# A change to a kernel

A Trainium2 kernel in Tile for eight cores. Each change is traced through the code before it is run; then its result is given, and at the end why.

## The inputs

From the reference program:

~~~python
kernel_name = 'mk_early_fusion_d1_tok_img1024_r4_a6e3a4'
~~~

The reference program's inputs, by name, type and shape, before any split over the cores:

~~~text
x: bfloat16 [32, 3, 96, 96]
txt: bfloat16 [32, 77, 256]
L0_tok_W: bfloat16 [256, 768]
L0_tok_b: bfloat16 [256]
L0_tok_cls_token: bfloat16 [1, 1, 256]
L0_tok_pos_enc: bfloat16 [1, 37, 256]
L0_attn_Wq: bfloat16 [256, 1024]
L0_attn_Wk: bfloat16 [256, 1024]
L0_attn_Wv: bfloat16 [256, 1024]
L0_attn_Wo: bfloat16 [1024, 256]
L0_ffn_router_w: bfloat16 [256, 8]
L0_ffn_router_b: bfloat16 [8]
L0_ffn_w1: bfloat16 [8, 256, 1024]
L0_ffn_b1: bfloat16 [8, 1024]
L0_ffn_w2: bfloat16 [8, 1024, 256]
L0_ffn_b2: bfloat16 [8, 256]
~~~

## The kernel

This version passes the check below.

~~~python
from concourse import mybir
import concourse.bass as bass
from concourse.libnrt import get_dma_mask_from_physical, logical_to_physical_core_id
A = mybir.ActivationFunctionType
ALU = mybir.AluOpType
AX = mybir.AxisListType
BF = mybir.dt.bfloat16
F16 = mybir.dt.float16
F32 = mybir.dt.float32
I32 = mybir.dt.int32
S = 114
NB = 4
D = 256
NE = 8
CAP = 570
SL = 128
SHIFT = 64
NEG = -1e30
def input_shard_spec():
    return {}
def kernel(tc, ins, outs):
    nc = tc.nc
    out = outs[0]
    PS = bass.MemoryType.PSUM
    groups = [list(range(8))]
    with tc.tile_pool(name="wt", bufs=1) as wp, tc.tile_pool(name="work", bufs=2) as kp:
        pools = [None]
        early = tc.tile_pool(name="early", bufs=1)
        fp = early.__enter__()
        def psum(shape, dt, tag):
            return pools[0].tile(shape, dt, tag=tag, name=tag, bufs=2)
        front = tc.tile_pool(name="psa", bufs=2, space=PS)
        pools[0] = front.__enter__()
        wtok = fp.tile([128, 2, 768], BF, name="wtok")
        nc.scalar.dma_start(out=wtok[:], in_=ins["L0_tok_W"].rearrange("(k p) f -> p k f", p=128))
        pid = nc.sync.partition_id()
        X = ins["x"].rearrange("b ch (nh p) w -> ch b p nh w", p=16)
        xs = fp.tile([48, NB, 6, 96], BF, name="xs")
        def load_x(eng, reg, j):
            for ch in range(3):
                eng.dma_start(
                    out=xs[ch * 16 : ch * 16 + 16, j],
                    in_=X[ch, bass.ds(reg + 8 * j, 1)].rearrange("o p n w -> (o p) n w"),
                )
        base = fp.tile([S, NB, D], BF, name="base")
        gpid = nc.gpsimd.partition_id()
        T = ins["txt"].rearrange("(j c) t d -> c t j d", c=8)
        pos = ins["L0_tok_pos_enc"].rearrange("o t d -> (o t) d")
        nc.scalar.dma_start(out=base[0:37], in_=pos.unsqueeze(1).to_broadcast([37, NB, D]))
        cb = wp.tile([2, D], BF, name="cb")
        wqk = wp.tile([128, 2, 2, 1024], BF, name="wqk")
        wv = wp.tile([128, 2, 1024], BF, name="wv")
        wo = wp.tile([128, 8, D], BF, name="wo")
        load_x(nc.sync, pid, 0)
        load_x(nc.sync, pid, 1)
        nc.sync.dma_start(out=wqk[:, 0], in_=ins["L0_attn_Wq"].rearrange("(k p) f -> p k f", p=128))
        load_x(nc.sync, pid, 2)
        nc.sync.dma_start(out=wqk[:, 1], in_=ins["L0_attn_Wk"].rearrange("(k p) f -> p k f", p=128))
        load_x(nc.sync, pid, 3)
        nc.sync.dma_start(out=wv[:], in_=ins["L0_attn_Wv"].rearrange("(k p) f -> p k f", p=128))
        nc.sync.dma_start(out=wo[:], in_=ins["L0_attn_Wo"].rearrange("(k p) f -> p k f", p=128))
        rwb = wp.tile([128, 2, NE], BF, name="rwb")
        nc.sync.dma_start(out=rwb[:], in_=ins["L0_ffn_router_w"].rearrange("(k p) e -> p k e", p=128))
        rbb = wp.tile([128, NE], BF, name="rbb")
        nc.sync.dma_start(out=rbb[:], in_=ins["L0_ffn_router_b"][:].unsqueeze(0).to_broadcast([128, NE]))
        b1r = wp.tile([64, 128], BF, name="b1r")
        nc.sync.dma_start(out=b1r[:], in_=ins["L0_ffn_b1"].rearrange("e (h p) -> (e h) p", p=128))
        b2r = wp.tile([128, D], BF, name="b2r")
        w1 = wp.tile([128, NE, 2, 1024], BF, name="w1")
        w2 = wp.tile([128, NE, 8, D], BF, name="w2")
        for e in range(NE):
            nc.sync.dma_start(out=w1[:, e], in_=ins["L0_ffn_w1"][e].rearrange("(k p) h -> p k h", p=128))
            nc.sync.dma_start(out=w2[:, e], in_=ins["L0_ffn_w2"][e].rearrange("(h p) d -> p h d", p=128))
        nc.scalar.preload_act_table_set("natural_log_exp_and_others")
        warm = wp.tile([128, 512], BF, name="warm")
        nc.vector.memset(warm[:], 0.0)
        idb = wp.tile([128, 128], BF, name="idb")
        xp = fp.tile([112, NB, 8, 37], BF, name="xp")
        WT = fp.tile([112, 8, D], BF, name="WT")
        idh = wp.tile([128, 128], F16, name="idh")
        idf = wp.tile([128, 128], F32, name="idf")
        ind = wp.tile([2, S], BF, name="ind")
        epst = wp.tile([128, 1], F32, name="epst")
        twot = wp.tile([128, 1], F32, name="twot")
        U = wp.tile([S, S], BF, name="U")
        ones = wp.tile([128, 128], BF, name="ones")
        xnT = wp.tile([128, 2, NB, 128], F16, name="xnT")
        oT = wp.tile([128, 8, NB, 128], F16, name="oT")
        qk = [wp.tile([128, 2, 2, 128], F16, name=f"qk{i}") for i in range(3)]
        pr = [wp.tile([S, 2, 2, 128], F16, name=f"pr{i}") for i in range(4)]
        v = wp.tile([S, NB, 16, 65], F16, name="v")
        gvT = wp.tile([128, NB, 128], F16, name="gvT")
        nc.vector.memset(WT[32:64], 0.0)
        nc.vector.memset(xp[32:64], 0.0)
        nc.vector.memset(xp[0:48, :, :, 0:1], 0.0)
        nc.vector.memset(xp[64:112, :, :, 0:1], 0.0)
        nc.vector.memset(epst[:], 1e-5)
        nc.vector.memset(twot[:], 2.0)
        with tc.manual_schedule(engines={mybir.EngineType.Pool}):
            nc.gpsimd.memset(b2r[:], 0.0)
            nc.gpsimd.memset(idb[:], 1.0)
            nc.gpsimd.affine_select(out=idb[:], in_=idb[:], pattern=[[-1, 128]], compare_op=ALU.is_equal, fill=0.0, base=0, channel_multiplier=1)
            nc.gpsimd.dma_start(out=base[37:S], in_=T[bass.ds(gpid, 1)].rearrange("o t j d -> (o t) j d"))
            nc.gpsimd.dma_start(out=cb[0:1], in_=ins["L0_tok_cls_token"].rearrange("a b d -> (a b) d"))
            nc.gpsimd.dma_start(out=cb[1:2], in_=ins["L0_tok_b"][:].unsqueeze(0))
            nc.gpsimd.memset(ind[:], 1.0)
            nc.gpsimd.affine_select(out=ind[:], in_=ind[:], pattern=[[-1, S]], compare_op=ALU.is_ge, fill=0.0, base=0, channel_multiplier=36)
            nc.gpsimd.affine_select(out=ind[:], in_=ind[:], pattern=[[1, S]], compare_op=ALU.is_ge, fill=0.0, base=0, channel_multiplier=-1)
            nc.gpsimd.memset(xnT[:, :, :, S:128], 0.0)
            for t in qk + pr:
                nc.gpsimd.memset(t[:, :, :, S:128], 0.0)
            nc.gpsimd.memset(v[:, :, :, 64:65], 1.0)
        nc.vector.tensor_copy(idh[:], idb[:])
        nc.vector.tensor_copy(idf[:], idb[:])
        for i in range(2):
            pwm = psum([128, 512], F32, "sc")
            for q in range(4):
                nc.tensor.matmul(pwm[:], lhsT=warm[:, 0:128], rhs=warm[:], start=True, stop=True)
        nc.sync.dma_start(out=b2r[0:NE], in_=ins["L0_ffn_b2"][:])
        for half in range(2):
            for q in range(4):
                pw = psum([48, 2, D], BF, "mm" if q % 2 else "sc")
                for i in range(2):
                    p2 = half * 8 + q * 2 + i
                    for db in range(2):
                        nc.tensor.transpose(
                            pw[:, i, db * 128 : db * 128 + 128],
                            wtok[:, db].rearrange("p (c e) -> p e c", e=16)[:, p2],
                            idb[:],
                        )
                [nc.vector.tensor_copy, nc.scalar.copy][q % 2](WT[half * SHIFT : half * SHIFT + 48, q * 2 : q * 2 + 2], pw[:])
        r1 = wp.tile([S, NB, D], F32, name="r1")
        mvs = wp.tile([S, 2, NB, 2], F32, name="mvs")
        rss = wp.tile([S, 2, NB], F32, name="rss")
        def ln_stats(src, which, b):
            st = kp.tile([S, 6], F32, name="st", bufs=4)
            nc.vector.bn_stats(st[:], src)
            mv, rs = mvs[:, which, b], rss[:, which, b : b + 1]
            nc.vector.bn_aggr(mv, st[:])
            nc.scalar.activation(rs, mv[:, 1:2], A.Ln, bias=epst[0:S])
            nc.scalar.activation(rs, rs, A.Exp, scale=-0.5)
            return mv, rs
        for b in range(NB):
            for half in range(2):
                cp = nc.vector.tensor_copy(
                    xp[half * SHIFT : half * SHIFT + 48, b, :, 1:37].rearrange("p e (h w) -> p h w e", h=6),
                    xs[:, b].rearrange("p h (w e) -> p h w e", e=16)[:, :, :, half * 8 : half * 8 + 8],
                )
                tc.keep_in_program_order(cp)
        for b in range(NB):
            ph = psum([S, D], F32, "sc")
            nc.tensor.matmul(ph[:], lhsT=idb[0:S, 0:S], rhs=base[:, b], start=True, stop=False)
            for q in range(8):
                nc.tensor.matmul(ph[0:37], lhsT=xp[:, b, q], rhs=WT[:, q], start=False, stop=False)
            nc.tensor.matmul(ph[:], lhsT=ind[:], rhs=cb[:], start=False, stop=True)
            mv, rs = ln_stats(ph[:], 0, b)
            xn = kp.tile([S, D], F16, name="xn")
            nc.vector.tensor_scalar(out=xn[:], in0=ph[:], scalar1=mv[:, 0:1], scalar2=rs, op0=ALU.subtract, op1=ALU.mult)
            rp = kp.tile([S, 1], F32, name="rp")
            nc.vector.tensor_scalar(out=rp[:], in0=rs, scalar1=1.0, scalar2=None, op0=ALU.add)
            nm = kp.tile([S, 1], F32, name="nm")
            nc.vector.scalar_tensor_tensor(out=nm[:], in0=mv[:, 0:1], scalar=-1.0, in1=rs, op0=ALU.mult, op1=ALU.mult)
            pt = psum([128, 2, S], F16, "ao")
            for k in range(2):
                nc.tensor.transpose(pt[:, k], xn[:, k * 128 : k * 128 + 128], idh[0:S, 0:S])
            nc.vector.tensor_copy(xnT[:, :, b, 0:S], pt[:])
            nc.scalar.activation(r1[:, b], ph[:], A.Identity, bias=nm[:], scale=rp[:])
        early.__exit__(None, None, None)
        late = tc.tile_pool(name="late", bufs=1)
        bp = late.__enter__()
        iot = wp.tile([S, SL, 4], F16, name="iot")
        idx = wp.tile([128, 128], F32, name="idx")
        pv8 = wp.tile([128, 8], F32, name="pv8")
        pv = wp.tile([128, 1], F32, name="pv")
        indt = wp.tile([S, NB, 32], BF, name="indt")
        wsel = wp.tile([32, NB, 128], BF, name="wsel")
        prow = wp.tile([32, NB], F32, name="prow")
        rbf = wp.tile([128, NE], F32, name="rbf")
        rwf = wp.tile([128, 2, NE], F32, name="rwf")
        cm = wp.tile([128, NE], F32, name="cm")
        b1T = wp.tile([128, 64], F32, name="b1T")
        idg = bp.tile([S, NE, NB, S + 1], F16, name="idg")
        PT = bp.tile([128, NE, NB, 128], F16, name="PT")
        def late_constants():
            nc.gpsimd.memset(ones[:], 1.0)
            nc.gpsimd.memset(U[:], 1.0)
            nc.gpsimd.affine_select(out=U[:], in_=U[:], pattern=[[1, S]], compare_op=ALU.is_ge, fill=0.0, base=0, channel_multiplier=-1)
            nc.gpsimd.memset(oT[:, :, :, S:128], 0.0)
            nc.gpsimd.memset(gvT[:], 0.0)
            nc.gpsimd.iota(iot[:], pattern=[[1, SL], [0, 4]], base=1, channel_multiplier=0, allow_small_or_imprecise_dtypes=True)
            nc.gpsimd.iota(pv8[:], pattern=[[1, 8]], base=0, channel_multiplier=0, allow_small_or_imprecise_dtypes=True)
            nc.gpsimd.tensor_copy(pv[:], pv8[:, bass.ds(gpid, 1)])
            nc.gpsimd.iota(idx[:].rearrange("p (b q) -> p b q", b=NB), pattern=[[-8, NB], [1, 32]], base=0, channel_multiplier=0, allow_small_or_imprecise_dtypes=True)
            nc.gpsimd.tensor_scalar(out=indt[:].rearrange("p b q -> p (b q)"), in0=idx[0:S], scalar1=pv[0:S], scalar2=None, op0=ALU.is_equal)
            nc.gpsimd.iota(prow[:], pattern=[[-8, NB]], base=0, channel_multiplier=1, allow_small_or_imprecise_dtypes=True)
            nc.gpsimd.tensor_scalar(out=prow[:], in0=prow[:], scalar1=pv[0:32], scalar2=None, op0=ALU.is_lt)
            nc.gpsimd.tensor_copy(wsel[:], prow[:].unsqueeze(2).to_broadcast([32, NB, 128]))
            nc.gpsimd.tensor_copy(rbf[:], rbb[:])
            pcm = psum([128, NE], F32, "ao")
            for k in range(2):
                nc.tensor.matmul(pcm[:], lhsT=ones[:], rhs=rwb[:, k], start=(k == 0), stop=(k == 1))
            nc.scalar.mul(cm[:], pcm[:], -1.0 / 256)
            for k in range(2):
                nc.gpsimd.tensor_tensor(out=rwf[:, k], in0=rwb[:, k], in1=cm[:], op=ALU.add)
            pb = psum([128, 64], BF, "ao")
            nc.tensor.transpose(pb[:], b1r[:], idb[0:64, 0:64])
            nc.scalar.copy(b1T[:], pb[:])
            nc.gpsimd.memset(PT[:, :, :, S:128], 0.0)
        h1 = wp.tile([S, NB, D], F32, name="h1")
        z16 = wp.tile([S, NB, D], F16, name="z16")
        lg = wp.tile([S, NB, NE], F32, name="lg")
        m01 = wp.tile([S, NB, NE], BF, name="m01")
        gate = wp.tile([S, NB, NE], F32, name="gate")
        rcs = wp.tile([S, 16, 4], F32, name="rcs")
        def v_proj(half, n):
            for b in (2 * half, 2 * half + 1):
                pv_ = psum([128, 8, 64], F32, "mm")
                for k in range(2):
                    nc.tensor.matmul(pv_[:], lhsT=xnT[:, k, b], rhs=wv[:, k, n * 512 : n * 512 + 512], start=(k == 0), stop=(k == 1))
                if b % 2:
                    nc.scalar.copy(v[:, b, n * 8 : n * 8 + 8, 0:64], pv_[0:S])
                else:
                    nc.vector.tensor_copy(v[:, b, n * 8 : n * 8 + 8, 0:64], pv_[0:S])
        def head_pair(half, hp):
            it = half * 8 + hp
            b0 = 2 * half
            pq = psum([128, 2, 2, S], F32, "mm")
            for t in range(2):
                for k in range(2):
                    nc.tensor.matmul(pq[:, t], lhsT=wqk[:, t, k, hp * 128 : hp * 128 + 128], rhs=xnT[:, k, b0 : b0 + 2, 0:S], start=(k == 0), stop=(k == 1))
            t = qk[it % 3]
            if it % 2:
                nc.vector.tensor_copy(t[:, :, :, 0:S], pq[:])
            else:
                nc.scalar.copy(t[:, :, :, 0:S], pq[:])
            if hp in (0, 4):
                v_proj(half, hp // 4)
            sc = psum([128, 2, 512], F32, "sc")
            for b in range(2):
                for h in range(2):
                    r = slice(h * 64, h * 64 + 64)
                    nc.tensor.matmul(sc[:, h, b * S : b * S + S], lhsT=t[r, 1, b], rhs=t[r, 0, b, 0:S], start=True, stop=True)
            p = pr[it % 4]
            nc.scalar.activation(p[:, :, :, 0:S], sc[0:S, :, 0 : 2 * S].rearrange("p h (b s) -> p h b s", b=2), A.Exp, scale=0.125, bias=twot[0:S])
            nc.gpsimd.affine_select(
                out=p[:, :, :, 0:S].rearrange("p h b s -> p (h b) s"),
                in_=p[:, :, :, 0:S].rearrange("p h b s -> p (h b) s"),
                pattern=[[0, 4], [1, S]], compare_op=ALU.is_ge, fill=0.0, base=0, channel_multiplier=-1,
            )
            weigh(half, hp, p, psum([128, 512], F32, "ao")[:])
        def weigh(half, hp, p, ao):
            two = lambda ap: ap.rearrange("p o b s -> p (o b) s")
            av = ao[:, 0:260].rearrange("p (h b d) -> p h b d", h=2, b=2)
            for h in range(2):
                for b in range(2):
                    nc.tensor.matmul(av[:, h, b], lhsT=p[:, h, b], rhs=v[:, bass.ds(half * 2 + b, 1), bass.ds(hp * 2 + h, 1)].rearrange("p q o d -> p (q o d)"), start=True, stop=True)
            rc = rcs[:, bass.ds(hp + half * 8, 1)].rearrange("p o g -> p (o g)")
            nc.vector.reciprocal(rc, av[0:S, :, :, 64].rearrange("p h b -> p (h b)"))
            o = kp.tile([S, 2, 2, 64], F16, name="o", bufs=4)
            nc.vector.tensor_tensor(
                out=o[:].rearrange("p b h d -> p h b d"),
                in0=av[0:S, :, :, 0:64],
                in1=rc.rearrange("p (h b) -> p h b", h=2).unsqueeze(3).to_broadcast([S, 2, 2, 64]),
                op=ALU.mult,
            )
            po = ao[:, 384:498].bitcast(F16).rearrange("p (b s) -> p b s", b=2)
            for b in range(2):
                nc.tensor.transpose(po[:, b], o[:, b].rearrange("p h d -> p (h d)"), idh[0:S, 0:S])
            nc.vector.tensor_copy(two(oT[:, bass.ds(hp, 1), bass.ds(half * 2, 2), 0:S]), po)
        def head_pair_true_max(half, hp):
            w = psum([128, 2, 512], F32, "sc")
            pq = w[:, 0, 0 : 4 * S].rearrange("p (t b s) -> p t b s", t=2, b=2)
            for t in range(2):
                for k in range(2):
                    nc.tensor.matmul(pq[:, t], lhsT=wqk[:, t, k, bass.ds(hp * 128, 128)], rhs=xnT[:, k, bass.ds(half * 2, 2), 0:S], start=(k == 0), stop=(k == 1))
            t = qk[0]
            nc.vector.tensor_copy(t[:, :, :, 0:S], pq)
            sc = w[:, 1, 0 : 4 * S].rearrange("p (h b s) -> p h b s", h=2, b=2)
            for b in range(2):
                for h in range(2):
                    r = slice(h * 64, h * 64 + 64)
                    nc.tensor.matmul(sc[:, h, b], lhsT=t[r, 0, b], rhs=t[r, 1, b, 0:S], start=True, stop=True)
            e = kp.tile([S, 4, S], F32, name="exact", bufs=1)
            nc.vector.tensor_copy(e[:], w[0:S, 1, 0 : 4 * S].rearrange("p (g s) -> p g s", g=4))
            nc.gpsimd.affine_select(out=e[:], in_=e[:], pattern=[[0, 4], [-1, S]], compare_op=ALU.is_ge, fill=NEG, base=0, channel_multiplier=1)
            mx = kp.tile([S, 4], F32, name="rowmax", bufs=1)
            nc.vector.tensor_reduce(out=mx[:], in_=e[:], axis=AX.X, op=ALU.max)
            nc.vector.tensor_tensor(out=e[:], in0=e[:], in1=mx[:].unsqueeze(2).to_broadcast([S, 4, S]), op=ALU.subtract)
            wt = kp.tile([S, 4, S], F16, name="weights", bufs=1)
            nc.scalar.activation(wt[:], e[:], A.Exp, scale=0.125)
            w2_ = psum([128, 2, 512], F32, "sc")
            pt = w2_[0:S, 0, 0 : 2 * S].bitcast(F16).rearrange("p (g s) -> p g s", g=4)
            for g in range(4):
                nc.tensor.transpose(pt[:, g], wt[:, g], idh[0:S, 0:S])
            p = pr[0]
            nc.vector.tensor_copy(p[:, :, :, 0:S].rearrange("p h b s -> p (h b) s"), pt)
            weigh(half, hp, p, w2_[:, 1])
        m8 = wp.tile([S, NB, 8], F32, name="m8")
        Pm = bp.tile([S, 2, NB, SL, 4], F16, name="Pm")
        slv = wp.tile([S, NB, NE], F16, name="slv")
        y16 = bp.tile([128, NE, D], F16, name="y16")
        xd = bp.tile([128, 2, NE, SL], F16, name="xd")
        def at(t, b):
            n = len(t.shape)
            letters = "o s e"[: 2 * n - 3]
            return t[:, bass.ds(b, 1)].rearrange("p " + letters + " -> p (" + letters[:3] + ")" + letters[3:])
        mvb = lambda b: at(mvs[:, 1], b)
        rsb = lambda b: rss[:, 1, bass.ds(b, 1)]
        def residual(b, pw):
            for hp in range(8):
                nc.tensor.matmul(pw, lhsT=at(oT[:, hp], b), rhs=wo[:, hp], start=(hp == 0), stop=(hp == 7))
            nc.vector.tensor_tensor(out=at(h1, b), in0=pw[0:S], in1=at(r1, b), op=ALU.add)
        def stats(b):
            st = kp.tile([S, 6], F32, name="st", bufs=4)
            nc.vector.bn_stats(st[:], at(h1, b))
            nc.vector.bn_aggr(mvb(b), st[:])
        def deviation(b):
            nc.scalar.activation(rsb(b), mvb(b)[:, 1:2], A.Ln, bias=epst[0:S])
            nc.scalar.activation(rsb(b), rsb(b), A.Exp, scale=-0.5)
        zt_ = lambda pz: pz[:, 0 : 2 * S].rearrange("p (k s) -> p k s", k=2)
        pl_ = lambda pz: pz[0:S, 256 : 256 + NE]
        ps_ = lambda pz: pz[0:S, 320 : 320 + NE]
        def transposed(b, pz, copy):
            zT = kp.tile([128, 2, S], F32, name="zT")
            src = at(h1, b)
            if not isinstance(b, int):
                fixed = kp.tile([S, D], F32, name="fixed", bufs=1)
                nc.vector.tensor_copy(fixed[:], src)
                src = fixed[:]
            for k in range(2):
                nc.tensor.transpose(zt_(pz)[:, k], src[:, k * 128 : k * 128 + 128], idf[0:S, 0:S])
            copy(zT[:], zt_(pz))
            return zT
        def router(zT, pz):
            for k in range(2):
                nc.tensor.matmul(pl_(pz), lhsT=zT[:, k], rhs=rwf[:, k], start=(k == 0), stop=(k == 1), skip_group_check=True)
        def logits(b, pz):
            nc.vector.scalar_tensor_tensor(out=at(lg, b), in0=pl_(pz), scalar=rsb(b), in1=rbf[0:S], op0=ALU.mult, op1=ALU.add)
        def top(b):
            nc.vector.max(at(m8, b), at(lg, b))
        def chosen(b):
            nc.vector.tensor_scalar(out=at(m01, b), in0=at(lg, b), scalar1=at(m8, b)[:, 1:2], scalar2=None, op0=ALU.is_ge)
        def earlier(src, bs, pz):
            for i in bs:
                nc.tensor.matmul(ps_(pz), lhsT=ones[0:S, 0:S], rhs=src[:, i], start=(i == 0), stop=False, skip_group_check=True)
        def count(b, pz, first=False):
            nc.tensor.matmul(ps_(pz), lhsT=U[:], rhs=at(m01, b), start=first, stop=True, skip_group_check=True)
        def slot(b, pz):
            nc.vector.tensor_tensor(out=at(slv, b), in0=ps_(pz), in1=at(m01, b), op=ALU.mult)
        def onehot(b, g):
            nc.vector.tensor_tensor(out=at(Pm[:, g], b), in0=iot[:], in1=at(slv, b)[:, g * 4 : g * 4 + 4].unsqueeze(1).to_broadcast([S, SL, 4]), op=ALU.is_equal)
        def normalise(b):
            nc.gpsimd.tensor_scalar(out=at(z16, b), in0=at(h1, b), scalar1=mvb(b)[:, 0:1], scalar2=rsb(b), op0=ALU.subtract, op1=ALU.mult)
        def post(b, prior):
            pw = psum([128, 2, 512], F32, "sc")
            pz = pw[:, 1]
            residual(b, pw[:, 0, 0:D])
            stats(b)
            deviation(b)
            router(transposed(b, pz, nc.vector.tensor_copy), pz)
            logits(b, pz)
            top(b)
            chosen(b)
            prior(pz)
            slot(b, pz)
            for g in range(2):
                onehot(b, g)
            normalise(b)
        def dispatch(pd, g, b, copy=nc.scalar.copy):
            for k in range(2):
                nc.tensor.matmul(pd[k][:], lhsT=z16[:, b, k * 128 : k * 128 + 128], rhs=Pm[:, g, b], start=(b == 0), stop=(b == 3))
            if b == 3:
                nc.vector.tensor_copy(xd[:, 0, g * 4 : g * 4 + 4], pd[0][:].rearrange("p (s e) -> p e s", e=4))
                copy(xd[:, 1, g * 4 : g * 4 + 4], pd[1][:].rearrange("p (s e) -> p e s", e=4))
        hTs = [bp.tile([128, 8, SL], F16, name=f"hT{i}") for i in range(4)]
        def up(e):
            hT = hTs[e % 4]
            p1 = psum([128, 2, 512], F32, "sc")[:].rearrange("p q (i s) -> p (q i) s", i=4)
            for hb in range(8):
                for k in range(2):
                    nc.tensor.matmul(p1[:, hb], lhsT=w1[:, e, k, hb * 128 : hb * 128 + 128], rhs=xd[:, k, e], start=(k == 0), stop=(k == 1))
            for hb in range(8):
                nc.scalar.activation(hT[:, hb], p1[:, hb], A.Gelu, bias=b1T[:, e * 8 + hb : e * 8 + hb + 1])
        okay = wp.tile([S, 64], F32, name="okay")
        good = wp.tile([S, 1], BF, name="good")
        safe = wp.tile([1, 1], I32, name="safe")
        gwarm = wp.tile([1, 1], F32, name="gwarm")
        m01c = wp.tile([S, NB, NE], BF, name="m01c")
        def gates_shifted():
            nc.vector.tensor_tensor(out=gate[:], in0=lg[:], in1=m8[:, :, 0:1].to_broadcast([S, NB, NE]), op=ALU.subtract)
        def gates():
            nc.scalar.activation(gate[:], gate[:], A.Exp)
            nc.scalar.activation(gwarm[:], gate[0:1, 0, 0:1], A.Gelu)
        for hp in range(8):
            head_pair(0, hp)
            tc.keep_in_program_order(
                nc.gpsimd.tensor_copy(idg[:, hp, :, 0:S], idh[0:S, 0:S].unsqueeze(1).to_broadcast([S, NB, S]))
            )
            if hp == 3:
                late_constants()
        for hp in range(8):
            head_pair(1, hp)
            if hp in (1, 4):
                b = hp // 4
                def prior(pz):
                    earlier(m01, range(b), pz)
                    count(b, pz, b == 0)
                post(b, prior)
        pd0 = [psum([128, 512], F32, "mm") for k in range(2)]
        for b in range(2):
            dispatch(pd0, 0, b)
        ws = [psum([128, 2, 512], F32, "sc") for i in range(2)]
        pzs = [w[:, 1] for w in ws]
        both = ((2, pzs[0]), (3, pzs[1]))
        for i in range(2):
            residual(2 + i, ws[i][:, 0, 0:D])
        sums = rcs[:].rearrange("p i g -> p (i g)")
        nc.vector.tensor_scalar(out=okay[:], in0=sums, scalar1=100.0, scalar2=None, op0=ALU.is_le)
        nc.vector.scalar_tensor_tensor(out=okay[:], in0=sums, scalar=1.0 / 60000, in1=okay[:], op0=ALU.is_ge, op1=ALU.mult)
        nc.vector.tensor_reduce(out=good[:], in_=okay[:], axis=AX.X, op=ALU.min)
        pf = psum([1, 1], F32, "ao")
        pd1 = [psum([128, 512], F32, "ao") for k in range(2)]
        ET = mybir.EngineType
        with tc.manual_schedule(engines={ET.PE, ET.DVE, ET.Activation}):
            def idle(n):
                for i in range(n):
                    nc.tensor.matmul(pd1[0][:], lhsT=warm[:, 0:128], rhs=warm[:], start=True, stop=True)
            nc.tensor.matmul(pf[:], lhsT=good[:], rhs=ones[0:S, 0:1], start=True, stop=True)
            stats(2)
            nc.vector.tensor_copy(safe[:], pf[:])
            stats(3)
            idle(1)
            zTs = [transposed(b, pz, nc.scalar.copy) for b, pz in both]
            for b, pz in both:
                deviation(b)
            idle(1)
            for zT, pz in zip(zTs, pzs):
                router(zT, pz)
            for b, pz in both:
                earlier(m01, range(2), pz)
            for b in range(2):
                dispatch(pd1, 1, b)
            for b, pz in both:
                logits(b, pz)
            for b, pz in both:
                top(b)
            for b, pz in both:
                chosen(b)
            nms = []
            for b, pz in both:
                nm = kp.tile([S, 1], F32, name="nm")
                nc.vector.scalar_tensor_tensor(out=nm[:], in0=mvb(b)[:, 0:1], scalar=-1.0, in1=rsb(b), op0=ALU.mult, op1=ALU.mult)
                nc.scalar.activation(z16[:, b], h1[:, b], A.Identity, bias=nm[:], scale=rsb(b))
            count(2, pzs[0])
            earlier(m01, (2,), pzs[1])
            count(3, pzs[1])
            gates_shifted()
            gates()
            for b, pz in both:
                slot(b, pz)
            for g in range(2):
                for b in (2, 3):
                    onehot(b, g)
            for g in range(2):
                for b in (2, 3):
                    dispatch([pd0, pd1][g], g, b)
            up(0)
        safe_rows = nc.values_load(safe[0:1, 0:1], min_val=0, max_val=S)
        with tc.If(safe_rows < S, preferred_fallthrough_block=False):
            with tc.For_i(0, 2) as half:
                with tc.For_i(0, 8) as hp:
                    head_pair_true_max(half, hp)
            nc.vector.memset(m01c[:], 0.0)
            with tc.For_i(0, NB) as b:
                def prior(pz):
                    earlier(m01c, range(NB), pz)
                    count(b, pz)
                    nc.vector.tensor_copy(at(m01c, b), at(m01, b))
                post(b, prior)
            gates_shifted()
            gates()
            again = [psum([128, 512], F32, "mm") for k in range(2)]
            for b in range(NB):
                dispatch(again, 0, b, nc.vector.tensor_copy)
                dispatch(pd1, 1, b, nc.vector.tensor_copy)
            up(0)
        cnt = psum([128, 512], F32, "ao")
        pc = cnt[0:32, 0:NE]
        for b in range(NB):
            nc.tensor.matmul(pc, lhsT=indt[:, b], rhs=m01[:, b], start=(b == 0), stop=(b == 3))
        pi = cnt[0:S, 32 : 32 + NB * NE].rearrange("p (b e) -> p b e", b=NB)
        nc.tensor.matmul(pi, lhsT=U[:], rhs=m01[:], start=True, stop=True)
        mine = wp.tile([32, NE], BF, name="mine")
        nc.vector.tensor_copy(mine[:], pc)
        incl = wp.tile([S, NB, NE], F32, name="incl")
        nm1 = wp.tile([S, NB, NE], F32, name="nm1")
        nc.vector.tensor_scalar(out=nm1[:], in0=m01[:], scalar1=-8192.0, scalar2=8192.0, op0=ALU.mult, op1=ALU.add)
        nc.vector.tensor_tensor(out=incl[:], in0=nm1[:], in1=pi, op=ALU.add)
        with tc.manual_schedule(engines={ET.PE}):
            up(1)
        every = wp.tile([32, 8, NE], BF, name="every")
        with tc.collective(replica_groups=groups, shared_outs=[every[:]], sems=1) as cc:
            (recv,) = cc.sems
            cc.remote_dma_broadcast_einops(every[:], mine[:], remote_sem=recv, repeat="R p f -> S p R f")
            cc.wait_inc(recv, 16, acquire=[every[:]])
        gk = wp.tile([S, NB, NE], F16, name="gk")
        sv = wp.tile([S, NB, NE], F16, name="sv")
        def local_gates():
            sm = wp.tile([S, NB], F32, name="sm")
            nc.vector.tensor_reduce(out=sm[:], in_=gate[:], axis=AX.X, op=ALU.add)
            nc.vector.reciprocal(sm[:], sm[:])
            nc.vector.tensor_tensor(out=gate[:], in0=gate[:], in1=sm[:].unsqueeze(2).to_broadcast([S, NB, NE]), op=ALU.mult)
        flag = wp.tile([1, 1], I32, name="flag")
        def capacity(incl):
            ev = wp.tile([32, NE], BF, name="ev")
            with nc.allow_low_precision("counts up to 114 are exact in bf16"):
                nc.vector.tensor_reduce(out=ev[:], in_=every[:].rearrange("p r e -> p e r"), axis=AX.X, op=ALU.add)
            poff = psum([128, NB, NE], F32, "ao")
            for b in range(NB):
                nc.tensor.matmul(poff[:, b], lhsT=wsel[:, b], rhs=ev[:], start=True, stop=True)
            pos_ = wp.tile([S, NB, NE], F32, name="pos_")
            nc.vector.tensor_tensor(out=pos_[:], in0=incl[:], in1=poff[0:S], op=ALU.add)
            nc.vector.scalar_tensor_tensor(out=gk[:], in0=pos_[:], scalar=CAP + 0.5, in1=gate[:], op0=ALU.is_le, op1=ALU.mult)
            nc.gpsimd.tensor_copy(idg[:, :, :, S : S + 1].rearrange("p e b o -> p b (e o)"), gk[:])
            nc.vector.scalar_tensor_tensor(out=sv[:], in0=pos_[:], scalar=CAP + 0.5, in1=slv[:], op0=ALU.is_le, op1=ALU.mult)
            mx = wp.tile([S, 1], F32, name="mx")
            nc.vector.tensor_reduce(out=mx[:], in_=sv[:].rearrange("p b e -> p (b e)"), axis=AX.X, op=ALU.max)
            over = wp.tile([S, 1], BF, name="over")
            nc.vector.tensor_scalar(out=over[:], in0=mx[:], scalar1=SL + 0.5, scalar2=None, op0=ALU.is_ge)
            return over
        def overflow(over):
            pf = psum([1, 1], F32, "mm")
            nc.tensor.matmul(pf[:], lhsT=over[:], rhs=ones[0:S, 0:1], start=True, stop=True)
            nc.vector.tensor_copy(flag[:], pf[:])
        def gated_b2():
            pgt = psum([NE, NB, S], F16, "ao")
            for b in range(NB):
                nc.tensor.transpose(pgt[:, b], gk[:, b], idh[0:S, 0:S])
            nc.vector.tensor_copy(gvT[0:NE, :, 0:S], pgt[:])
        def down(e, between=lambda: None):
            hT = hTs[e % 4]
            pt = psum([128, NB, S + 1], F32, "ao")
            p2 = psum([128, D], F32, "mm")
            def transposed_onehots():
                for b in range(NB):
                    nc.tensor.matmul(pt[:, b], lhsT=Pm[:, e // 4, b, :, e % 4], rhs=idg[:, e, b], start=True, stop=True)
            if e > 1:
                transposed_onehots()
            for hb in range(8):
                nc.tensor.matmul(p2[:], lhsT=hT[:, hb], rhs=w2[:, e, hb], start=(hb == 0), stop=(hb == 7))
            between()
            if e <= 1:
                transposed_onehots()
            gs = kp.tile([128, 1], F32, name="gs")
            nc.vector.tensor_reduce(out=gs[:], in_=pt[:, :, S], axis=AX.X, op=ALU.add)
            nc.vector.tensor_scalar(out=y16[:, e], in0=p2[:], scalar1=gs[:], scalar2=None, op0=ALU.mult)
            nc.vector.tensor_copy(PT[:, e, :, 0:S], pt[:, :, 0:S])
        def one_expert(e):
            one = lambda ap: ap.rearrange("p o f -> p (o f)")
            Pe = kp.tile([S, NB, SL], F16, name="Pe", bufs=1)
            nc.vector.tensor_tensor(
                out=Pe[:],
                in0=iot[:, :, 0].unsqueeze(1).to_broadcast([S, NB, SL]),
                in1=sv[:, :, bass.ds(e, 1)].to_broadcast([S, NB, SL]),
                op=ALU.is_equal,
            )
            pd = psum([128, 2, SL], F32, "mm")
            xe = kp.tile([128, 2, SL], F16, name="xe", bufs=1)
            for k in range(2):
                for b in range(NB):
                    nc.tensor.matmul(pd[:, k], lhsT=z16[:, b, k * 128 : k * 128 + 128], rhs=Pe[:, b], start=(b == 0), stop=(b == 3))
            nc.vector.tensor_copy(xe[:], pd[:])
            hT = kp.tile([128, 8, SL], F16, name="hTo", bufs=1)
            for q in range(2):
                p1 = psum([128, 4, SL], F32, "mm")
                for i in range(4):
                    hb = q * 4 + i
                    for k in range(2):
                        nc.tensor.matmul(p1[:, i], lhsT=one(w1[:, bass.ds(e, 1), k, hb * 128 : hb * 128 + 128]), rhs=xe[:, k], start=(k == 0), stop=(k == 1))
                up_ = kp.tile([128, 4, SL], F32, name="upo", bufs=1)
                nc.vector.tensor_copy(up_[:], p1[:])
                for i in range(4):
                    hb = q * 4 + i
                    nc.scalar.activation(hT[:, hb], up_[:, i], A.Gelu, bias=b1T[:, bass.ds(e * 8 + hb, 1)])
            pt = psum([128, NB, S + 1], F32, "ao")
            for b in range(NB):
                nc.tensor.matmul(pt[:, b], lhsT=Pe[:, b], rhs=one(idg[:, bass.ds(e, 1), b]), start=True, stop=True)
            gs = kp.tile([128, 1], F32, name="gso", bufs=1)
            nc.vector.tensor_reduce(out=gs[:], in_=pt[:, :, S], axis=AX.X, op=ALU.add)
            PTe = kp.tile([128, NB, S], F16, name="PTe", bufs=1)
            nc.vector.tensor_copy(PTe[:], pt[:, :, 0:S])
            p2 = psum([128, D], F32, "ao")
            for hb in range(8):
                nc.tensor.matmul(p2[:], lhsT=hT[:, hb], rhs=one(w2[:, bass.ds(e, 1), hb]), start=(hb == 0), stop=(hb == 7))
            ye = kp.tile([128, D], F16, name="ye", bufs=1)
            nc.vector.tensor_scalar(out=ye[:], in0=p2[:], scalar1=gs[:], scalar2=None, op0=ALU.mult)
            for b in range(NB):
                pe = psum([S, D], F32, "ao")
                nc.tensor.matmul(pe[:], lhsT=PTe[:, b], rhs=ye[:], start=True, stop=True)
                nc.vector.tensor_tensor(out=h1[:, b], in0=h1[:, b], in1=pe[:], op=ALU.add)
        res = bp.tile([128, NB, D], BF, name="res")
        nc.gpsimd.memset(res[96:128], 0.0)
        allr = [wp.tile([128, 8, D], BF, name=f"allr{b}") for b in range(NB)]
        gather = tc.collective(replica_groups=groups, shared_outs=[t[:] for t in allr], sems=NB)
        cc = gather.__enter__()
        in_order = lambda: tc.manual_schedule(engines={mybir.EngineType.PE})
        with in_order():
            local_gates()
            over = capacity(incl)
            up(2)
            down(0, lambda: overflow(over))
            up(3)
        more = nc.values_load(flag[0:1, 0:1], min_val=0, max_val=S)
        with tc.If(more > 0, preferred_fallthrough_block=False):
            with tc.For_i(0, 3):
                nc.vector.tensor_scalar(out=sv[:], in0=sv[:], scalar1=-float(SL), scalar2=None, op0=ALU.add)
                with tc.For_i(0, NE) as e:
                    one_expert(e)
        with in_order():
            for e in range(1, NE):
                if e + 3 < NE:
                    up(e + 3)
                down(e)
                if e == 3:
                    gated_b2()
            for b in range(NB):
                po = psum([128, D], F32, ("sc", "sc", "mm", "ao")[b])
                nc.tensor.matmul(po[:], lhsT=gvT[:, b], rhs=b2r[:], start=True, stop=False)
                for e in range(NE):
                    nc.tensor.matmul(po[:], lhsT=PT[:, e, b], rhs=y16[:, e], start=False, stop=(e == 7))
                nc.vector.tensor_tensor(out=res[0:S, b], in0=po[0:S], in1=h1[:, b], op=ALU.add)
        for arm in tc.SwitchCoreId([mybir.EngineType.Pool, mybir.EngineType.SP], n=512):
            rank = arm.logical % 8
            phys = lambda r: logical_to_physical_core_id(arm.logical - rank + r, arm.node_id_4, trn_type="TRN2")
            to = phys(0)
            masks = [get_dma_mask_from_physical(phys(r), to) for r in range(8)]
            for b in range(NB):
                cc.remote_dma(
                    allr[b][:, rank],
                    res[:, b],
                    remote_sem=cc.sems[b],
                    pid=to % 8,
                    routing_id=arm.pa.rid,
                    dma_engine_mask=masks[rank],
                )
            if rank == 0:
                own = lambda b: nc.sync.dma_start(out=out[8 * b], in_=res[0:S, b])
                own(0)
                own(1)
                for b in range(NB):
                    cc.wait_inc(cc.sems[b], sum(bin(m).count("1") for m in masks), acquire=[allr[b][:]])
                    nc.sync.dma_start(out=out[8 * b + 1 : 8 * b + 8].rearrange("r t d -> t r d"), in_=allr[b][0:S, 1:8])
                    if b + 2 < NB:
                        own(b + 2)
        gather.__exit__(None, None, None)
        front.__exit__(None, None, None)
        late.__exit__(None, None, None)
~~~

## The check

Each version is built for the chip and then run in the instruction-level simulator with its race detector on. The run must end, and the outputs must be finite and agree with the reference within bounds. A version can fail by a data race, a semaphore race, a deadlock, NaN or inf, wrong values, a read of memory that it has not written, or a refusal by the build. The simulator fills memory that was never written with NaN and refuses most reads of bytes that still belong to an earlier tile. Tile gives a tile its slot at its first write; tiles of one tag take their slots in the order in which the code first writes them, while other ready work may be reordered; a deadlock over slots is found when the kernel is built. The race detector takes semaphore waits and drains, with what follows from them, as order. Queue order serves between TensorE's matmuls and transposes, except in the row-tile case below; on another engine it does not order a compute instruction's write after an earlier compute instruction's read, whatever the distance. It also counts as data races, when nothing orders them, two engines on one PSUM bank and 32-partition quadrant, reads included; two matmuls from different row tiles of one tiling mode into one bank and quadrant; and two Pool instructions in which different Q7 cores both read or both write the same 16 partitions, the cores being counted from each operand's start partition. A wait on an engine's compute instruction covers its earlier compute instructions. Most reads of SBUF or PSUM bytes last written under another tensor's name are refused, padding included.

## Change 1, to the kernel above

~~~diff
--- before.py
+++ after.py
@@ -386,6 +386,25 @@
         safe = wp.tile([1, 1], I32, name="safe")
         gwarm = wp.tile([1, 1], F32, name="gwarm")
         m01c = wp.tile([S, NB, NE], BF, name="m01c")
+        mine = wp.tile([32, NE], BF, name="mine")
+        incl = wp.tile([S, NB, NE], F32, name="incl")
+        nm1 = wp.tile([S, NB, NE], F32, name="nm1")
+        sm = wp.tile([S, NB], F32, name="sm")
+        def count_matmuls(cnt):
+            pc = cnt[0:32, 352 : 352 + NE]
+            for b in range(NB):
+                nc.tensor.matmul(pc, lhsT=indt[:, b], rhs=m01[:, b], start=(b == 0), stop=(b == 3))
+            pi = cnt[0:S, 384 : 384 + NB * NE].rearrange("p (b e) -> p b e", b=NB)
+            nc.tensor.matmul(pi, lhsT=U[:], rhs=m01[:], start=True, stop=True)
+            return pc, pi
+        def counts(pc, pi):
+            nc.vector.tensor_copy(mine[:], pc)
+            nc.vector.tensor_scalar(out=nm1[:], in0=m01[:], scalar1=-8192.0, scalar2=8192.0, op0=ALU.mult, op1=ALU.add)
+            nc.vector.tensor_tensor(out=incl[:], in0=nm1[:], in1=pi, op=ALU.add)
+        def gates_scaled():
+            nc.vector.tensor_reduce(out=sm[:], in_=gate[:], axis=AX.X, op=ALU.add)
+            nc.vector.reciprocal(sm[:], sm[:])
+            nc.vector.tensor_tensor(out=gate[:], in0=gate[:], in1=sm[:].unsqueeze(2).to_broadcast([S, NB, NE]), op=ALU.mult)
         def gates_shifted():
             nc.vector.tensor_tensor(out=gate[:], in0=lg[:], in1=m8[:, :, 0:1].to_broadcast([S, NB, NE]), op=ALU.subtract)
         def gates():
@@ -436,34 +455,36 @@
             idle(1)
             for zT, pz in zip(zTs, pzs):
                 router(zT, pz)
+            nms = [kp.tile([S, 1], F32, name="nm") for b in (2, 3)]
+            for (b, pz), nm in zip(both, nms):
+                nc.gpsimd.tensor_scalar(out=nm[:], in0=mvb(b)[:, 0:1], scalar1=rsb(b), scalar2=-1.0, op0=ALU.mult, op1=ALU.mult)
+                nc.scalar.activation(z16[:, b], h1[:, b], A.Identity, bias=nm[:], scale=rsb(b))
+            dispatch(pd1, 1, 0)
+            for b, pz in both:
+                logits(b, pz)
             for b, pz in both:
                 earlier(m01, range(2), pz)
-            for b in range(2):
-                dispatch(pd1, 1, b)
-            for b, pz in both:
-                logits(b, pz)
             for b, pz in both:
                 top(b)
             for b, pz in both:
                 chosen(b)
-            nms = []
-            for b, pz in both:
-                nm = kp.tile([S, 1], F32, name="nm")
-                nc.vector.scalar_tensor_tensor(out=nm[:], in0=mvb(b)[:, 0:1], scalar=-1.0, in1=rsb(b), op0=ALU.mult, op1=ALU.mult)
-                nc.scalar.activation(z16[:, b], h1[:, b], A.Identity, bias=nm[:], scale=rsb(b))
             count(2, pzs[0])
             earlier(m01, (2,), pzs[1])
             count(3, pzs[1])
+            dispatch(pd1, 1, 1)
             gates_shifted()
             gates()
             for b, pz in both:
                 slot(b, pz)
+            pcpi = count_matmuls(pzs[0])
             for g in range(2):
                 for b in (2, 3):
                     onehot(b, g)
+            counts(*pcpi)
             for g in range(2):
                 for b in (2, 3):
                     dispatch([pd0, pd1][g], g, b)
+            gates_scaled()
             up(0)
         safe_rows = nc.values_load(safe[0:1, 0:1], min_val=0, max_val=S)
         with tc.If(safe_rows < S, preferred_fallthrough_block=False):
@@ -483,21 +504,9 @@
             for b in range(NB):
                 dispatch(again, 0, b, nc.vector.tensor_copy)
                 dispatch(pd1, 1, b, nc.vector.tensor_copy)
+            gates_scaled()
             up(0)
-        cnt = psum([128, 512], F32, "ao")
-        pc = cnt[0:32, 0:NE]
-        for b in range(NB):
-            nc.tensor.matmul(pc, lhsT=indt[:, b], rhs=m01[:, b], start=(b == 0), stop=(b == 3))
-        pi = cnt[0:S, 32 : 32 + NB * NE].rearrange("p (b e) -> p b e", b=NB)
-        nc.tensor.matmul(pi, lhsT=U[:], rhs=m01[:], start=True, stop=True)
-        mine = wp.tile([32, NE], BF, name="mine")
-        nc.vector.tensor_copy(mine[:], pc)
-        incl = wp.tile([S, NB, NE], F32, name="incl")
-        nm1 = wp.tile([S, NB, NE], F32, name="nm1")
-        nc.vector.tensor_scalar(out=nm1[:], in0=m01[:], scalar1=-8192.0, scalar2=8192.0, op0=ALU.mult, op1=ALU.add)
-        nc.vector.tensor_tensor(out=incl[:], in0=nm1[:], in1=pi, op=ALU.add)
-        with tc.manual_schedule(engines={ET.PE}):
-            up(1)
+            counts(*count_matmuls(psum([128, 512], F32, "mm")))
         every = wp.tile([32, 8, NE], BF, name="every")
         with tc.collective(replica_groups=groups, shared_outs=[every[:]], sems=1) as cc:
             (recv,) = cc.sems
@@ -505,13 +514,8 @@
             cc.wait_inc(recv, 16, acquire=[every[:]])
         gk = wp.tile([S, NB, NE], F16, name="gk")
         sv = wp.tile([S, NB, NE], F16, name="sv")
-        def local_gates():
-            sm = wp.tile([S, NB], F32, name="sm")
-            nc.vector.tensor_reduce(out=sm[:], in_=gate[:], axis=AX.X, op=ALU.add)
-            nc.vector.reciprocal(sm[:], sm[:])
-            nc.vector.tensor_tensor(out=gate[:], in0=gate[:], in1=sm[:].unsqueeze(2).to_broadcast([S, NB, NE]), op=ALU.mult)
         flag = wp.tile([1, 1], I32, name="flag")
-        def capacity(incl):
+        def capacity():
             ev = wp.tile([32, NE], BF, name="ev")
             with nc.allow_low_precision("counts up to 114 are exact in bf16"):
                 nc.vector.tensor_reduce(out=ev[:], in_=every[:].rearrange("p r e -> p e r"), axis=AX.X, op=ALU.add)
@@ -605,8 +609,8 @@
         cc = gather.__enter__()
         in_order = lambda: tc.manual_schedule(engines={mybir.EngineType.PE})
         with in_order():
-            local_gates()
-            over = capacity(incl)
+            up(1)
+            over = capacity()
             up(2)
             down(0, lambda: overflow(over))
             up(3)
@@ -618,9 +622,9 @@
                     one_expert(e)
         with in_order():
             for e in range(1, NE):
+                down(e)
                 if e + 3 < NE:
                     up(e + 3)
-                down(e)
                 if e == 3:
                     gated_b2()
             for b in range(NB):
~~~

### Trace

1. Hunks in order.
   - Hunk A creates `mine`, `incl`, `nm1` and `sm` early in `wp`. It defines `count_matmuls` (columns 352:360 and 384:416 of a bank), `counts` and `gates_scaled`.
   - Hunk B, in the manual block, moves `nm` to Pool, puts the `z16` activations and `logits` earlier, and splits the two `dispatch(pd1, 1, b)`. It adds `count_matmuls(pzs[0])`, `counts` and `gates_scaled`.
   - Hunk C adds `gates_scaled()` and a recount in an "mm" tile to the `If`. It removes the "ao" tile `cnt` and the early `up(1)`.
   - Hunk D drops `local_gates` and makes `capacity` take `incl` from the enclosing scope.
   - Hunk E puts `up(1)` before `capacity()`.
   - Hunk F puts `down(e)` before `up(e + 3)`.

2. Columns of `pzs[0]`. The bank is `w[:, 1]`, 512 fp32 columns. `zt_` has 0:228, `pl_` 256:264 and `ps_` 320:328. The new `pc` has 352:360 and `pi` 384:416, since NB * NE = 32. Nothing overlaps and 416 is below 512. `residual` wrote `ws[0][:, 0]`, the other bank.

3. Do the new `start=True` flags clear a sum still being built? The Trainium skill's PSUM page says that `first_mm` clears written-bits over the whole bank on the quadrants written, but not the data. PE order on `pzs[0]` is: transposes, `router`, `earlier(m01, range(2))` with start at i = 0, `count(2)` with start False, then `pc` b = 0..3 with start at 0, then `pi` with start True. `ps_` is complete at `count(2)`, and `pc` is complete at b = 3 before `pi` starts. For `pzs[1]`, `earlier` 0 and 1, `earlier((2,))` with start False, and `count(3)` have no start between them, because `pc` goes to the other bank. The sums hold. The groups in `pzs[0]` follow each other, each ended by `stop=True` before the next starts, so none is open when `pc` begins.

4. `logits` now precedes `earlier`. Can DVE read `pl_` while PE writes `ps_` in the same bank? The two are traced as accesses to one tile, `ws[0]` or `ws[1]`, and dependencies within a tensor are kept per bank, so `earlier` waits for `logits`. `logits` itself waits for `router`. Likewise `pc` waits for `slot(2)`, which reads `ps_`. `counts` reads `pc` and `pi` after the last matmul there.

5. Could the three in-order queues form a cycle?
   - PE: routers, `dispatch(pd1,1,0)`, `earlier` (needs `logits`), `count(2)`, `earlier((2,))`, `count(3)` (need `chosen`), `dispatch(pd1,1,1)`, `pc` and `pi` (need `slot(2)`), dispatches of b = 2, 3 (need `onehot` and `z16`), `up(0)`.
   - DVE: `logits`, `top`, `chosen`, `gates_shifted`, `slot(2)`, `slot(3)`, four `onehot`, `counts`, the xd copies, `gates_scaled`. `slot(3)` needs `count(3)`, which PE reaches before `pc`. `counts` needs only `pi`.
   - ACT: the zT copies, `deviation` 2 and 3, `z16[:, 2]`, `z16[:, 3]`, Exp on `gate`, Gelu for `gwarm`, xd copies, then `up`. `z16` needs `nm` from Pool, which needs `bn_aggr` and `deviation`, both earlier. Every wait points backward.

6. The Pool `tensor_scalar` is new. Its operands are `mvb(b)[:, 0:1]` and `rsb(b)`, F32 in SBUF, plus an immediate and an SBUF output, so the rule against PSUM on GpSimd is kept. The value is mean * rs * -1, as before. Do the Q7 cores cross? All operands start at partition 0, so core k stays on its own 16. Pool is not in the manual set, but its dependency on ACT's second activation in `deviation` is traced. Earlier Pool work (`normalise` for b = 0, 1, the `idg` copies) depends on nothing later.

7. Two `nm` tiles are requested before either is written. `kp` has bufs=2 and slots are given at first write. The previous two users are the front loop's b = 2 and 3, released after the `r1` activations. Two live tiles fit.

8. Is anything read before its first write? `pi` takes `rhs=m01[:]` for all four b. m01 0 and 1 come from `post`, and 2 and 3 from `chosen`, which precedes `count_matmuls`. `indt` and `U` come from `late_constants` or earlier. `dispatch(pd1, 1, 0)` reads `z16[:, 0]` and `Pm[:, 1, 0]`, both written in `post(0)`. `gates_scaled` reads `gate` after Exp. Its in-place write follows the `gwarm` read of `gate[0:1, 0, 0:1]` through a traced write-after-read edge.

9. Accumulation in `pd1`. Both `idle(1)` calls write `pd1[0]` before `dispatch(pd1, 1, 0)` with start=True. After that only b = 1, 2, 3 with start False touch it. "ao" slots: `pf` has one and `pd1[0]` the other. `pd1[1]` takes `pf`'s slot after the copy to `safe`, which DVE issues before `stats(3)`. No block results.

10. Slot of "sc" at `up(0)`: its tile needs `ws[0]` or `ws[1]` released. The last reader of `ws[0]` is now `counts`, before the xd copies on DVE, and PE has issued its inputs. No cycle.

11. The repair path. Would `gate` be normalised twice? `gates_shifted()` rewrites `gate` from `lg - m8` over all [S, NB, NE], then Exp, then one `gates_scaled`. `m01` is rewritten by `post`, and `counts` overwrites `mine`, `nm1` and `incl` whole. Without this recount they would be stale, but the line `counts(*count_matmuls(psum([128, 512], F32, "mm")))` supplies it. Its tile needs one of `again`'s two slots; both are read out at b = 3 by `nc.vector.tensor_copy`, so one frees inside the block.

12. After the `If`, the collective sends `mine`, written on both routes before it. The removed `cnt` takes its own readers along. `capacity()` reads `incl` and `gate`, finished earlier. `nm1` keeps -8192 * m01 + 8192, so the arithmetic is the old one. `sm` is F32 as before.

13. hT rotation in Hunk F.
    - Before the loop: `up(0)` fills hTs[0], `up(1)` hTs[1], `up(2)` hTs[2], `down(0)` reads hTs[0], `up(3)` fills hTs[3].
    - e = 1: `down(1)` reads hTs[1], then `up(4)` writes hTs[0], last read by `down(0)`.
    - e = 4: `down(4)` reads hTs[0], holding expert 4, then `up(7)` writes hTs[3], last read by `down(3)`.
    - e = 7: `down(7)` reads hTs[3], holding expert 7.

    No expert is overwritten early.

14. PSUM in the tail. "ao" serves `poff`, then one `pt` per `down`, then `pgt` after `down(3)`; DVE empties each. `up` uses "sc" and `p2` uses "mm". Swapping `down` and `up` crosses no tag, so no tile waits for a later PE instruction. `up(1)` now sits after the exchange and still reads an unchanged `xd`.

15. Space and names. The `wp` tiles are the same ones moved up, `sm` included, each name created once. The later `capacity(incl)` call and the uses of `pc` and `pi` are gone together.

16. Weighing. No step gives a fault. The riskiest access is `pc`/`pi` written into the bank of `pzs[0]` beside `ps_`. It is closed by `slot(b, pz)` standing before `pcpi = count_matmuls(pzs[0])`, with the same-bank dependency, and by `count(2)` being complete. The next risk is the Pool `nm` feeding in-order ACT, closed by its inputs all coming earlier. The forecast is a pass.

Verdict before the run: it passes the check (chance of passing: 85 in 100).

### Result

The version passed the check.

## Why change 1 passed

A near version read memory that it had not written, or went out of bounds:

~~~text
concourse.bass_interp.WorkerFailure: Worker process crashed during simulation: 1 (exit code 1), 2 (exit code 1), 3 (exit code 1), 4 (exit code 1), 5 (exit code 1), 6 (exit code 1), 7 (exit code 1), 8 (exit code 1)
Worker 1 raised RuntimeError: Attempt to read data for sbuf tensor hT1_420 (id: 85) accessed memory that's uninitialized
(The other workers' errors are in this exception's `raised`, and on stderr.)
~~~

From that version to this one (the hunks that bear on the fault; 4 others are left out):

~~~diff
--- before.py
+++ after.py
@@ -609,4 +610,5 @@
         in_order = lambda: tc.manual_schedule(engines={mybir.EngineType.PE})
         with in_order():
+            up(1)
             over = capacity()
             up(2)
~~~

The place where this rewrite could most easily break is the supply of expert 1's hidden tile. The diff deletes the `up(1)` that stood after the counts. `down(1)` reads `hT = hTs[e % 4]`, which is `hTs[1]`, and only `up(1)` fills it for expert 1. The new `up(1)` at the top of the block holding `over = capacity()` keeps it right: `hTs[1]` is written before the loop reaches `down(1)`.

The near version has no `up(1)` there. At e = 1 its loop runs `down(1)` and `up(4)`. Their order there is not printed, but it does not matter, because `up(4)` writes `hTs[0]`. `hTs[1]` is first written by `up(5)` at e = 2, so the read in `down(1)` meets unwritten memory. The message names `hT1_420`, the tile made by `name=f"hT{i}"` with i = 1. The rule is the check's: a version can fail by a read of memory that it has not written, as this matmul's read does.

Swapping `down(e)` and `up(e + 3)` is safe as well: `up(e + 3)` writes `hTs[(e + 3) % 4]`, last read by `down(e - 1)`. The counts put into the bank of `pzs[0]` hold because `count(2, pzs[0])` has finished its sum and `slot` reads it before `count_matmuls` writes; Tile orders two engines' accesses to the same bank of one tensor, and the matmuls among themselves keep queue order.

On a chip. No chip run of this version is shown, and a pass in the simulator leaves that open.

The trace in hindsight. The forecast was right. Step 13 decided it: it listed `up(1)` filling `hTs[1]` before the loop and followed the rotation to e = 7. Step 9 is false where it says of `pd1` "After that only b = 1, 2, 3 with start False touch it". On the repair path `dispatch(pd1, 1, b, nc.vector.tensor_copy)` runs again from b = 0 with start True; that restart rebuilds the sum and does no harm. The pass, in the build and in the run, settles the slot and queue-order doubts of steps 5, 9 and 10. Whether the simulated inputs entered the `If` of step 11 is not shown, so that path rests on reading.

To carry over. When a change moves or removes a producer call such as `up(1)`, find for each consumer call the producer that fills the same rotating tile, and check that it is still present and comes first.
